# A change to a kernel

A Trainium2 kernel in raw Bass. Each change is traced through the code before it is run; then its result is given, and at the end why.

## The inputs

The reference program's inputs, by name, type and shape:

~~~text
x: float32 [8, 256, 160]
ctx_2048: float32 [8, 512, 256]
fside_S_0: float32 [256]
L0_xattn_Wq: float32 [160, 160]
L0_xattn_Wk: float32 [256, 160]
L0_xattn_Wv: float32 [256, 160]
L0_xattn_Wk_ip: float32 [256, 160]
L0_xattn_Wv_ip: float32 [256, 160]
L0_xattn_Wout: float32 [160, 160]
L0_xattn_bout: float32 [160]
L1_xattn_Wq: float32 [160, 160]
L1_xattn_Wk: float32 [160, 256]
L1_xattn_Wv: float32 [160, 256]
L1_xattn_Wk_ip: float32 [160, 256]
L1_xattn_Wv_ip: float32 [160, 256]
L1_xattn_Wo: float32 [160, 160]
L1_xattn_bo: float32 [160]
~~~

## The kernel

This version passes the check below. Parts that the changes do not touch are left out, as marked.

~~~python
from contextlib import ExitStack
import concourse.bass as bass
from concourse import mybir
F32 = mybir.dt.float32
BF16 = mybir.dt.bfloat16
ACT = mybir.ActivationFunctionType
ALU = mybir.AluOpType
AX = mybir.AxisListType.X
B, S, C, CD, L, T = 8, 256, 160, 256, 512, 77
H = 20
D = C // H
SCALE = float(D) ** -0.5
SEM_SCALE = 0.5
P = 128
LAYERS = 2
ITEMS = LAYERS * B
HG = 4
NG = H // HG
QT = S // P
KC = L // P
PARTS = 3
STACK = PARTS * PARTS * D
MROW = 96
MR = 2 * PARTS
KROWS = MROW + MR
RING = 10
FUSED = 4
VW = 32
IPC = 9
class Signal:
    def __init__(self, sem, per, unit=1):
        self.sem, self.per, self.unit = sem, per, unit
    def start(self, eng):
        eng.sem_inc(self.sem, self.per * self.unit)
# ... lines 35 to 45 stand in the diff
        def sb(name, shape, dt=F32):
            return ctx.enter_context(nc.sbuf_tensor(name, shape, dt))
        def sem(name):
            return ctx.enter_context(nc.semaphore(name))
        wkt = sb("wkt", [P, 2, 3 * P])
        wki = sb("wki", [P, 2, 3 * P])
        wvt = sb("wvt", [P, 2, LAYERS * C])
        wvi = sb("wvi", [P, 2, LAYERS * C])
        wq_sb = sb("wq_sb", [P, LAYERS, 2, 2 * P])
        wo_sb = sb("wo_sb", [P, LAYERS, NG, C])
# ... lines 56 to 64 stand in the diff
        qt32 = sb("qt32", [P, 2, S])
        gram = sb("gram", [T, L])
        e_txt = sb("e_txt", [P, QT, T])
# ... lines 68 to 70 left out
        ks = sb("ks", [P, NG, HG, L], BF16)
        qs = sb("qs", [P, NG, HG, S], BF16)
        vals = sb("vals", [P, LAYERS, B, KC + 1, C])
        vtile = sb("vtile", [P, NG, KC, HG, VW])
        probs = sb("probs", [P, RING, KC * S])
        sem_q = sb("sem_q", [P, QT, L - T])
        sem_k = sb("sem_k", [P, PARTS, KC * S], BF16)
        fused = sb("fused", [P, FUSED, L - T], BF16)
        mx = sb("mx", [P, NG, QT, 2, HG])
        mres = sb("mres", [P, QT, 2, HG])
# ... lines 81 to 87 stand in the diff
        q_parts = sb("q_parts", [P, PARTS, 2 * S], BF16)
        q_rest = sb("q_rest", [P, 2 * S])
        UNITS = ["k0", "krem", "q", "k1", "s0", "s1"]
# ... lines 91 to 95 left out
        bank = [ctx.enter_context(nc.psum_tensor(f"bank{i}", [P, 512], F32)) for i in range(2)]
        sc = [ctx.enter_context(nc.psum_tensor(f"by_key{i}", [P, 2, 512], F32)) for i in range(2)]
        pv_bank = ctx.enter_context(nc.psum_tensor("pv_bank", [P, 512], F32))
# ... lines 99 to 106 stand in the diff
        waited_dve = sem("waited_dve")
# ... lines 108 to 119 stand in the diff
        m_split = Signal(sem("m_split"), 4 * NG)
        m_turned = Signal(sem("m_turned"), NG)
        m_row_out = Signal(sem("m_row_out"), NG)
        m_row_in = Signal(sem("m_row_in"), HG * NG, 16)
        s_ready = Signal(sem("s_ready"), H)
        probs_ready = Signal(sem("probs_ready"), H)
        v_placed = Signal(sem("v_placed"), NG)
        pv_ready = Signal(sem("pv_ready"), NG)
# ... lines 128 to 137 stand in the diff
        y_stored = Signal(sem("y_stored"), 2, 16)
        q1_mm = Signal(sem("q1_mm"), 1)
        q1_hi = Signal(sem("q1_hi"), 1)
# ... lines 141 to 159 stand in the diff
        block = ctx.enter_context(nc.Block())
        def passes(item):
            def run(eng):
                for layer in range(LAYERS):
                    n0 = layer * B
                    item(n0, layer)
                    with eng.Fori(n0 + 1, n0 + B - 1) as n:
                        item(n, layer)
                    item(n0 + B - 1, layer)
# ... lines 169 to 209 stand in the diff
                        if load_next:
                            sp.wait_ge(products.sem, products.at(b, pe_job["v4"]))
                            load_batch(b + 1)
                        sp.wait_ge(dve_prep.sem, dve_prep.at(b, dve_job["semq1"]))
                        sp.dma_start(sem_q_dram[b], sem_q[:, :, :]).then_inc(sem_q_stored.sem, 16)
                    sp.wait_ge(split_done.sem, split_done.at(b, 2 * u + 2))
                    done = unit_stored[u].sem
                    src = parts[u]
# ... lines 218 to 223 stand in the diff
                            dst = k_stack[int(name[1]), b, r, :, 0:P, :]
                            sp.dma_start(dst.rearrange("i c k -> c i k"), src).then_inc(done, 16)
                        elif name == "krem":
                            for layer in range(LAYERS):
                                dst = k_stack[layer, b, r, :, P:C, :]
                                sp.dma_start(dst.rearrange("i c k -> c i k"),
                                             src[layer * CT:(layer + 1) * CT]).then_inc(done, 16)
                        else:
                            dst = q_stack[0, b, :, r, 0:P, :]
# ... lines 233 to 243 stand in the diff
                sp.dma_start(ks[0:STACK, g, :, :], k_stack[layer, b].rearrange(
                    "j i (d h) k -> (j i d) h k", d=D)[:, HG * g:HG * g + HG, :]).then_inc(kq_in[g].sem, 16)
# ... lines 246 to 258 left out
            def item(n, layer):
                b = n - layer * B
                edge = isinstance(n, int)
                last_of_layer = edge and b == B - 1
                nxt = None if edge and n == ITEMS - 1 else ((1, 0) if last_of_layer else (layer, b + 1))
                for g in range(NG):
# ... lines 265 to 270 stand in the diff
                            sp.wait_ge(q1_stored.sem, q1_stored.at(nxt[1], 6))
                        load_kq(*nxt, g - 1)
# ... lines 273 to 298 left out
            def store_y(n, layer):
                sp.wait_ge(y_ready.sem, y_ready.at(n, 2))
                dst = (x1_dram if layer == 0 else out)[n - layer * B]
# ... lines 302 to 305 left out
            sp.wait_ge(y_stored.sem, y_stored.at(ITEMS - 1, 2))
        @block.gpsimd
# ... lines 308 to 317 stand in the diff
                    pool.wait_ge(unit_stored[u].sem, unit_stored[u].at(b, 0))
                    pool.sem_inc(waited_pool, 1)
                    pool.tensor_copy(parts[u][:, 1, :], rest[u]).then_inc(split_done.sem, 1)
# ... lines 321 to 331 left out
            def split_max(n, g):
# ... lines 333 to 344 left out
                pool.wait_ge(m_split.sem, m_split.at(n, at + 2))
                pool.sem_inc(waited_pool, 1)
# ... lines 347 to 362 stand in the diff
            for g in range(NG - 1):
                place_values(0, 0, 0, g)
            split_max(0, 0)
            def item(n, layer):
                b = n - layer * B
                edge = isinstance(n, int)
                last_of_layer = edge and b == B - 1
                nxt = None if edge and n == ITEMS - 1 else ((1, 0) if last_of_layer else (layer, b + 1))
                for g in range(NG):
# ... lines 372 to 379 left out
                    if g >= 2 and nxt is not None:
                        pool.wait_ge(pv_ready.sem, pv_ready.at(n, g - 1))
                        place_values(n + 1, *nxt, g - 2)
                    if g == NG - 1 and nxt is not None:
# ... lines 384 to 392 stand in the diff
                        pool.sem_inc(waited_pool, 1)
                        pool.tensor_copy(q_parts[:, 1, :], q_rest[:, :]).then_inc(q1_split.sem, 1)
                        pool.wait_ge(q1_split.sem, q1_split.at(n - 1, 1))
# ... lines 396 to 407 stand in the diff
                        "v2": ("d", "s1_r", 0), "txt": ("d", "k0_r", 1), "v3": ("d", "krem_r", 1),
                        "v4": ("d", "q_r", 1), "pT": ("d", "k1_r", 1), "semq0": ("a", "gram", 1),
                        "semq1": ("a", "v0", 1), "s0": ("a", "v1", 1), "s1": ("a", "v2", 1)}[name]
                sig, jobs = (act_prep, act_job) if last[0] == "a" else (dve_prep, dve_job)
# ... lines 412 to 417 stand in the diff
                    free_bank(b, name)
                    for w, ks_ in ((wkt, slice(0, T)), (wki, slice(T, L))):
                        for a in range(2):
                            mm = pe.matmul(o[:, ks_], w[:, a, cols], ctx_sb[:, a, ks_],
                                           start=(a == 0), stop=(a == 1))
                    done(mm)
                def values(i):
                    name = f"v{i}"
                    o = pbank[(pe_job[name] - 1) % 8][:, 0:LAYERS * C]
                    free_bank(b, name)
                    w = wvt if i == 0 else wvi
                    c = max(i - 1, 0)
                    for a in range(2):
                        mm = pe.matmul(o, ctx_sb[:, a, c * P:(c + 1) * P], w[:, a, :],
                                       start=(a == 0), stop=(a == 1))
                    done(mm)
                pe.wait_ge(ctx_in.sem, ctx_in.at(b, 2))
# ... lines 435 to 440 stand in the diff
                    pe.matmul(o[:, m, :], wq_sb[:, 0, 0, m * P:(m + 1) * P], x_sb[:, 0, :], start=True, stop=False)
                    mm = pe.matmul(o[:, m, :], wq_sb[0:CT, 0, 1, m * P:(m + 1) * P], x_sb[0:CT, 1, :],
# ... lines 443 to 467 left out
                pe.wait_ge(act_prep.sem, act_prep.at(b, act_job["pT"]))
# ... lines 469 to 472 left out
                for h in range(2):
                    free_bank(b, f"s{h}")
                    for c in range(2):
                        k = 2 * h + c
                        mm = pe.matmul(pbank[6 + h][:, c * S:(c + 1) * S], gram[:, k * P:(k + 1) * P],
                                       pT_txt[:, :], start=True, stop=True)
                    done(mm)
# ... lines 480 to 541 stand in the diff
                for m in range(2):
                    o = misc[:, m * S:(m + 1) * S]
                    pe.matmul(o, wq_sb[:, 1, 0, m * P:(m + 1) * P], y_sb[:, 0, :], start=True, stop=False)
                    mm = pe.matmul(o, wq_sb[0:CT, 1, 1, m * P:(m + 1) * P], y_sb[0:CT, 1, :],
# ... lines 546 to 577 stand in the diff
                        if g == 2 and q1_here(n, layer):
                            pe.wait_ge(q1_rest.sem, q1_rest.at(n - 1, 1))
# ... lines 580 to 599 stand in the diff
                    mm = pe.matmul(misc[0:c1 - c0, m * S:(m + 1) * S], wo_sb[:, 1, g, c0:c1],
                                   hs[:, g, :], start=(g == 0), stop=(g == NG - 1))
            mm.then_inc(y_mm.sem, 1)
        @block.scalar
# ... lines 604 to 610 stand in the diff
                    return pbank[(pe_job[name] - 1) % 8]
                def copy(name, dst, src, **kw):
                    return act.activation(dst, src, kw.pop("func", ACT.Copy), **kw).then_inc(act_prep.sem, 1)
# ... lines 614 to 616 left out
                def values(i):
                    act.wait_ge(products.sem, products.at(b, pe_job[f"v{i}"]))
                    keep = {"scale": rows_sb[:, i:i + 1]} if i < 2 else {}
                    copy("v", vals[:, :, bass.ds(b, 1), i, :].rearrange("p l a c -> p (l a) c"),
                         bank_of(f"v{i}")[:, 0:LAYERS * C].rearrange("p (l c) -> p l c", l=LAYERS), **keep)
# ... lines 622 to 632 left out
                act.wait_ge(products.sem, products.at(b, pe_job["gram"]))
# ... lines 634 to 640 left out
                for i in range(3, 5):
                    values(i)
                act.wait_ge(products.sem, products.at(b, pe_job["pT"]))
# ... lines 644 to 659 stand in the diff
                act.activation(mrow[:, :], misc[0:MR * HG, :].bitcast(BF16)[:, 0:S], ACT.Copy)\
                    .then_inc(m_row_out.sem, 1)
            def copy_pv(n, g):
                act.wait_ge(pv_ready.sem, pv_ready.at(n, g + 1))
                act.wait_ge(hs_ready.sem, hs_ready.at(n, g))
                act.activation(pv_sb[:, :], pv_bank[:, 0:S], ACT.Copy).then_inc(pv_copied.sem, 1)
            take_m_rows(0, 0)
# ... lines 667 to 674 stand in the diff
                        copy_pv(n - 1, NG - 1)
                    if g < NG - 1:
# ... lines 677 to 684 stand in the diff
                        act.activation(q_parts[:, 0, :], misc[:, :], ACT.Copy).then_inc(q1_hi.sem, 1)
            passes(item)(act)
            copy_pv(ITEMS - 1, NG - 1)
        @block.vector
# ... lines 689 to 695 stand in the diff
                def take_rest(u):
                    name = UNITS[u]
                    dve.wait_ge(act_prep.sem, act_prep.at(b, act_job[name + "_hi"]))
# ... lines 699 to 708 left out
                dve.wait_ge(act_prep.sem, act_prep.at(b, act_job["e1"]))
# ... lines 710 to 714 left out
                dve.wait_ge(sem_q_stored.sem, sem_q_stored.at(b, 0))
                for t in range(QT):
                    dve.wait_ge(products.sem, products.at(b, pe_job[f"semq{t}"]))
# ... lines 718 to 743 stand in the diff
                dve.wait_ge(y_stored.sem, y_stored.at(n, 0))
                for m, rows in enumerate((P, CT)):
                    dve.scalar_tensor_tensor(out=y_sb[0:rows, m, :], in0=misc[0:rows, m * S:(m + 1) * S],
# ... lines 747 to 769 stand in the diff
                        dve.wait_ge(q1_hi.sem, q1_hi.at(n - 1, 1))
                        dve.wait_ge(q1_split.sem, q1_split.at(n - 1, 0))
                        dve.tensor_tensor(q_rest[:, :], misc[:, :], q_parts[:, 0, :], ALU.subtract)\
# ... lines 773 to 778 stand in the diff
           L1_xattn_Wv_ip, L1_xattn_Wo, L1_xattn_bo):
    import numpy as np
# ... lines 781 to 798 left out
    kind = np.zeros((MR, L), f)
    kind[:PARTS, :T] = -1
    kind[PARTS:, T:] = -1
    ones = np.zeros((P, KC, VW), f)
# ... lines 803 to 819 stand in the diff
        "wv_ip": np.concatenate([np.asarray(L0_xattn_Wv_ip), np.asarray(L1_xattn_Wv_ip).T], axis=1),
        "wq": wq,
        "wo": np.stack([by_value_rows(L0_xattn_Wout), by_value_rows(np.asarray(L1_xattn_Wo).T)]),
        "bo": np.stack([np.asarray(L0_xattn_bout), np.asarray(L1_xattn_bo)]),
# ... lines 824 to 830 stand in the diff
    nc = bacc.Bacc("TRN2", target_bir_lowering=False, num_devices=1)
    args = [nc.dram_tensor(k, v.shape, mybir.dt.from_np(v.dtype), kind="ExternalInput").ap()
# ... lines 833 to 837 left out
~~~

## The check

Each version is built for the chip and then run in the instruction-level simulator with its race detector on. The run must end, and the outputs must be finite and agree with the reference within bounds. A version can fail by a data race, a semaphore race, a deadlock, NaN or inf, wrong values, a read of memory that it has not written, or a refusal by the build. The simulator fills memory that was never written with NaN and refuses most reads of bytes that still belong to an earlier tile.

## Change 1, to the kernel above

~~~diff
--- before.py
+++ after.py
@@ -35,11 +35,12 @@
     def at(self, turn, count):
         return turn * (self.per * self.unit) + (self.per + count) * self.unit
 def build(nc, xT, ctxT, mask, wk_text, wk_ip, wv_text, wv_ip, wq, wo, bo,
-          ident, key_kind, value_ones, den_of, first_rows, out):
+          ident, key_kind, value_ones, den_pick, first_rows, out):
     k_stack = nc.dram_tensor("k_stack", (LAYERS, B, PARTS, PARTS, D * H, L), BF16, kind="Internal").ap()
     q_stack = nc.dram_tensor("q_stack", (LAYERS, B, PARTS, PARTS, D * H, S), BF16, kind="Internal").ap()
     sem_q_dram = nc.dram_tensor("sem_q_dram", (B, P, QT, L - T), F32, kind="Internal").ap()
     sem_k_dram = nc.dram_tensor("sem_k_dram", (B, P, PARTS, KC * S), BF16, kind="Internal").ap()
+    sem_k32_dram = nc.dram_tensor("sem_k32_dram", (B, P, KC * S), F32, kind="Internal").ap()
     x1_dram = nc.dram_tensor("x1_dram", (B, C, S), F32, kind="Internal").ap()
     CT = C - P
     with ExitStack() as ctx:
@@ -56,9 +57,9 @@
         bo_sb = sb("bo_sb", [P, LAYERS, 2])
         id_f = sb("id_f", [P, P])
         id_b = sb("id_b", [P, P], BF16)
-        den_sb = sb("den_sb", [P, P])
+        pick_sb = sb("pick_sb", [P, 2 * HG])
         rows_sb = sb("rows_sb", [P, 2])
-        mask_sb = sb("mask_sb", [P, S])
+        mask_sb = sb("mask_sb", [P, LAYERS, QT])
         ctx_sb = sb("ctx_sb", [P, 2, L])
         x_sb = sb("x_sb", [P, 2, S])
         kt32 = sb("kt32", [P, 2, T])
@@ -81,7 +82,9 @@
         mpart = sb("mpart", [P, QT, 2, PARTS, HG], BF16)
         mrow = sb("mrow", [MR * HG, S], BF16)
         pv_sb = sb("pv_sb", [P, S])
-        inv = sb("inv", [P, S])
+        inv = sb("inv", [P, QT, HG, 2])
+        inv_wide = sb("inv_wide", [P, QT, HG, VW])
+        sem_k32 = sb("sem_k32", [P, KC * S])
         hs = sb("hs", [P, NG, S])
         res = sb("res", [P, 2, S])
         y_sb = sb("y_sb", [P, 2, S])
@@ -99,8 +102,10 @@
         misc = ctx.enter_context(nc.psum_tensor("misc", [P, 512], F32))
         pbank = [sc[0][:, 0, :], sc[0][:, 1, :], sc[1][:, 0, :], sc[1][:, 1, :],
                  bank[0][:, :], bank[1][:, :], pv_bank[:, :], misc[:, :]]
-        consts_in = sem("consts_in")
+        keys_in = sem("keys_in")
+        weights_in = sem("weights_in")
         init_done = sem("init_done")
+        gram_zeroed = sem("gram_zeroed")
         kinds_in = sem("kinds_in")
         id_b_ready = sem("id_b_ready")
         waited_pool = sem("waited_pool")
@@ -108,12 +113,13 @@
         ctx_in = Signal(sem("ctx_in"), 2, 16)
         x_in = Signal(sem("x_in"), 2, 16)
         products = Signal(sem("products"), 16)
-        act_prep = Signal(sem("act_prep"), 18)
+        act_prep = Signal(sem("act_prep"), 20)
         dve_prep = Signal(sem("dve_prep"), 13)
         split_done = Signal(sem("split_done"), 12)
         unit_stored = [Signal(sem(f"stored_{u}"), k, 16) for u, k in zip(UNITS, (3, 6, 6, 3, 1, 1))]
         sem_q_stored = Signal(sem("sem_q_stored"), 1, 16)
-        prep_signals = [ctx_in, x_in, products, act_prep, dve_prep, split_done, sem_q_stored, *unit_stored]
+        sem_k32_stored = Signal(sem("sem_k32_stored"), 1, 16)
+        prep_signals = [ctx_in, x_in, products, act_prep, dve_prep, split_done, sem_q_stored, sem_k32_stored, *unit_stored]
         kq_in = [Signal(sem(f"kq_in{g}"), 2, 16) for g in range(NG)]
         a_ready = Signal(sem("a_ready"), 2 * H)
         a_taken = Signal(sem("a_taken"), 2 * H)
@@ -128,10 +134,12 @@
         pv_copied = Signal(sem("pv_copied"), NG)
         den_ready = Signal(sem("den_ready"), NG)
         inv_ready = Signal(sem("inv_ready"), NG)
-        hs_unmasked = Signal(sem("hs_unmasked"), NG)
+        inv_widened = Signal(sem("inv_widened"), NG)
+        scale_ready = Signal(sem("scale_ready"), NG)
+        s_added = Signal(sem("s_added"), 2 * NG)
         hs_ready = Signal(sem("hs_ready"), NG)
         sem_q_in = Signal(sem("sem_q_in"), 1, 16)
-        sem_k_in = Signal(sem("sem_k_in"), 1, 16)
+        sem_k_in = Signal(sem("sem_k_in"), 2, 16)
         res_in = Signal(sem("res_in"), 2, 16)
         y_mm = Signal(sem("y_mm"), 1)
         y_ready = Signal(sem("y_ready"), 2)
@@ -141,19 +149,19 @@
         q1_rest = Signal(sem("q1_rest"), 1)
         q1_split = Signal(sem("q1_split"), 2)
         q1_stored = Signal(sem("q1_stored"), 6, 16)
-        pe_signals = [a_ready, m_turned, s_ready, pv_ready, den_ready, y_mm, q1_mm, products]
+        pe_signals = [a_ready, m_turned, s_ready, pv_ready, den_ready, scale_ready, y_mm, q1_mm, products]
         act_signals = [act_prep, m_row_out, probs_ready, pv_copied, q1_hi]
-        dve_signals = [dve_prep, a_taken, inv_ready, y_ready, q1_rest]
-        pool_signals = [split_done, m_split, v_placed, hs_unmasked, hs_ready, q1_split]
-        dma_signals = [ctx_in, x_in, *unit_stored, sem_q_stored, *kq_in, m_row_in, sem_q_in, sem_k_in,
+        dve_signals = [dve_prep, a_taken, s_added, inv_ready, hs_ready, y_ready, q1_rest]
+        pool_signals = [split_done, m_split, v_placed, inv_widened, q1_split]
+        dma_signals = [ctx_in, x_in, *unit_stored, sem_q_stored, sem_k32_stored, *kq_in, m_row_in, sem_q_in, sem_k_in,
                        res_in, y_stored, q1_stored]
-        N_CONST = 7 + 5 * LAYERS + HG
+        N_WEIGHTS = 6 + 5 * LAYERS
         pe_job = {n: i + 1 for i, n in enumerate(
             ["k0", "krem", "q", "k1", "gram", "v0", "v1", "v2",
              "txt", "v3", "v4", "pT", "semq0", "semq1", "s0", "s1"])}
         act_job = {n: i + 1 for i, n in enumerate(
             ["k0_32", "k0_hi", "krem_32", "krem_hi", "q_32", "q_hi", "k1_hi", "gram", "v0", "v1", "v2",
-             "e0", "e1", "v3", "v4", "pT", "s0_hi", "s1_hi"])}
+             "e0", "e1", "v3", "v4", "pT", "s0_32", "s0_hi", "s1_32", "s1_hi"])}
         dve_job = {n: i + 1 for i, n in enumerate(
             ["k0_r", "krem_r", "q_r", "k1_r", "max", "nmax", "rsum", "p0", "p1", "semq0", "semq1",
              "s0_r", "s1_r"])}
@@ -169,41 +177,37 @@
             return run
         def q1_here(n, layer):
             return (layer == 0 and not (isinstance(n, int) and n == 0)) or (isinstance(n, int) and n == B)
+        def made(layer, j):
+            return (2, 1, 4, 3)[j] if layer == 0 else j + 1
         def y_here(n):
             return not (isinstance(n, int) and n == 0)
         @block.sync
         def _(sp):
             for s in dma_signals:
                 s.start(sp)
-            def const(dst, src):
-                sp.dma_start(dst, src).then_inc(consts_in, 16)
-            const(wkt[:, :, :], wk_text.rearrange("(a p) c -> p a c", p=P))
-            const(wki[:, :, :], wk_ip.rearrange("(a p) c -> p a c", p=P))
+            def load_batch(b):
+                sp.dma_start(ctx_sb[:, 0, :], ctxT[b, 0:P, :]).then_inc(ctx_in.sem, 16)
+                sp.dma_start(ctx_sb[:, 1, :], ctxT[b, P:CD, :]).then_inc(ctx_in.sem, 16)
+                sp.dma_start(x_sb[:, 0, :], xT[b, 0:P, :]).then_inc(x_in.sem, 16)
+                sp.dma_start(x_sb[0:CT, 1, :], xT[b, P:C, :]).then_inc(x_in.sem, 16)
+            def const(dst, src, arrived=weights_in):
+                sp.dma_start(dst, src).then_inc(arrived, 16)
+            const(wkt[:, :, :], wk_text.rearrange("(a p) c -> p a c", p=P), keys_in)
+            const(wki[:, :, :], wk_ip.rearrange("(a p) c -> p a c", p=P), keys_in)
+            load_batch(0)
             for layer in range(LAYERS):
                 const(wq_sb[:, layer, 0, :], wq[layer, 0:P, :])
                 const(wq_sb[0:CT, layer, 1, :], wq[layer, P:C, :])
             const(wvt[:, :, :], wv_text.rearrange("(a p) c -> p a c", p=P))
             const(wvi[:, :, :], wv_ip.rearrange("(a p) c -> p a c", p=P))
             const(id_f[:, :], ident)
-            const(den_sb[:, :], den_of)
             const(rows_sb[:, :], first_rows)
+            const(pick_sb[:, :], den_pick)
             for layer in range(LAYERS):
                 const(wo_sb[:, layer, :, :], wo[layer])
                 const(bo_sb[:, layer, 0:1], bo[layer, 0:P].rearrange("(p a) -> p a", a=1))
                 const(bo_sb[0:CT, layer, 1:2], bo[layer, P:C].rearrange("(p a) -> p a", a=1))
-            sp.wait_ge(init_done, 4)
-            for j in range(HG):
-                const(mask_sb[VW * j + IPC:VW * j + IPC + D, :],
-                      mask.rearrange("(a s) -> a s", a=1).broadcast_to((D, S)))
-            for g in range(NG):
-                for j in range(HG):
-                    sp.dma_start(ks[MROW:KROWS, g, j, :], key_kind).then_inc(kinds_in, 16)
-                    sp.dma_start(vtile[:, g, :, j, :], value_ones).then_inc(kinds_in, 16)
-            def load_batch(b):
-                sp.dma_start(ctx_sb[:, 0, :], ctxT[b, 0:P, :]).then_inc(ctx_in.sem, 16)
-                sp.dma_start(ctx_sb[:, 1, :], ctxT[b, P:CD, :]).then_inc(ctx_in.sem, 16)
-                sp.dma_start(x_sb[:, 0, :], xT[b, 0:P, :]).then_inc(x_in.sem, 16)
-                sp.dma_start(x_sb[0:CT, 1, :], xT[b, P:C, :]).then_inc(x_in.sem, 16)
+            const(mask_sb[:, 0, :], mask)
             def store_batch(b, load_next):
                 for u, name in enumerate(UNITS):
                     if name == "s0":
@@ -218,6 +222,8 @@
                     if name in ("s0", "s1"):
                         h = int(name[1])
                         sp.dma_start(sem_k_dram[b, :, :, h * L:(h + 1) * L], src).then_inc(done, 16)
+                        if name == "s1":
+                            sp.dma_start(sem_k32_dram[b], sem_k32[:, :]).then_inc(sem_k32_stored.sem, 16)
                         continue
                     for r in range(PARTS):
                         if name in ("k0", "k1"):
@@ -233,11 +239,15 @@
                             sp.dma_start(dst.rearrange("j c k -> c j k"), src[:, :, 0:S]).then_inc(done, 16)
                             dst = q_stack[0, b, :, r, P:C, :]
                             sp.dma_start(dst.rearrange("j c k -> c j k"), src[0:CT, :, S:2 * S]).then_inc(done, 16)
-            load_batch(0)
             with sp.Fori(0, B - 1) as b:
                 store_batch(b, True)
             store_batch(B - 1, False)
-            for s in (*unit_stored, sem_q_stored):
+            sp.wait_ge(init_done, 4)
+            for g in range(NG):
+                for j in range(HG):
+                    sp.dma_start(ks[MROW:KROWS, g, j, :], key_kind).then_inc(kinds_in, 16)
+                    sp.dma_start(vtile[:, g, :, j, :], value_ones).then_inc(kinds_in, 16)
+            for s in (*unit_stored, sem_q_stored, sem_k32_stored):
                 sp.wait_ge(s.sem, s.at(B - 1, s.per))
             sp.wait_ge(kinds_in, 2 * H * 16)
             def load_kq(layer, b, g):
@@ -265,6 +275,8 @@
                     if g == 0 and layer == 0:
                         sp.wait_ge(s_ready.sem, s_ready.at(n, 0))
                         sp.dma_start(sem_k[:, :, :], sem_k_dram[b]).then_inc(sem_k_in.sem, 16)
+                        sp.wait_ge(s_added.sem, s_added.at(n, 0))
+                        sp.dma_start(sem_k32[:, :], sem_k32_dram[b]).then_inc(sem_k_in.sem, 16)
                     if g >= 1 and nxt is not None:
                         sp.wait_ge(s_ready.sem, s_ready.at(n, HG * g))
                         if g == 1 and nxt[0] == 1:
@@ -308,10 +320,11 @@
         def _(pool):
             for s in pool_signals:
                 s.start(pool)
-            pool.memset(mask_sb[:, :], 1.0).then_inc(init_done, 1)
+            pool.memset(mask_sb[:, 1, :], 1.0).then_inc(init_done, 1)
+            pool.memset(gram[:, 0:T], 0.0).then_inc(gram_zeroed, 1)
             pool.memset(ks[:, :, :, :], 0.0).then_inc(init_done, 1)
             pool.memset(qs[:, :, :, :], 0.0).then_inc(init_done, 1)
-            pool.memset(gram[:, 0:T], 0.0).then_inc(init_done, 1)
+            pool.memset(inv_wide[:, :, :, :], 0.0).then_inc(init_done, 1)
             with pool.Fori(0, B) as b:
                 for u, name in enumerate(UNITS):
                     pool.wait_ge(dve_prep.sem, dve_prep.at(b, dve_job[name + "_r"]))
@@ -347,16 +360,16 @@
                 pool.tensor_copy(part(1), r1).then_inc(s, 1)
                 pool.wait_ge(m_split.sem, m_split.at(n, at + 3))
                 pool.tensor_tensor(part(2), r1, part(1), ALU.subtract).then_inc(s, 1)
-            def normalise(n, layer, g):
+            def widen(n, layer, g):
                 pool.wait_ge(inv_ready.sem, inv_ready.at(n, g + 1))
-                pool.wait_ge(y_mm.sem, y_mm.at(n, 0))
-                pool.tensor_tensor(hs[:, g, :], pv_sb[:, :], inv[:, :], ALU.mult)\
-                    .then_inc((hs_unmasked if layer == 0 else hs_ready).sem, 1)
-                if layer == 0:
-                    pool.wait_ge(hs_unmasked.sem, hs_unmasked.at(n, g + 1))
-                    pool.wait_ge(consts_in, N_CONST * 16)
-                    pool.tensor_tensor(hs[:, g, :], hs[:, g, :], mask_sb[:, :], ALU.mult)\
-                        .then_inc(hs_ready.sem, 1)
+                pool.wait_ge(scale_ready.sem, scale_ready.at(n, g))
+                pool.sem_inc(waited_pool, 1)
+                shape = (P, QT, HG, IPC)
+                pool.tensor_copy(inv_wide[:, :, :, 0:IPC], inv[:, :, :, 0:1].broadcast_to(shape))
+                pool.tensor_tensor(inv_wide[:, :, :, IPC:2 * IPC], inv[:, :, :, 1:2].broadcast_to(shape),
+                                   mask_sb[:, layer, :].rearrange("p (t a b) -> p t a b", a=1, b=1)
+                                   .broadcast_to(shape), ALU.mult).then_inc(inv_widened.sem, 1)
+            pool.wait_ge(weights_in, N_WEIGHTS * 16)
             for s in (act_prep,):
                 pool.wait_ge(s.sem, s.at(B - 1, act_job["s1_hi"]))
             pool.wait_ge(kinds_in, 2 * H * 16)
@@ -384,9 +397,9 @@
                         pool.wait_ge(pv_ready.sem, pv_ready.at(n, NG - 1))
                         place_values(n + 1, *nxt, NG - 2)
                     if g > 0:
-                        normalise(n, layer, g - 1)
+                        widen(n, layer, g - 1)
                     elif not (edge and n == 0):
-                        normalise(n - 1, 0 if edge and n == B else layer, NG - 1)
+                        widen(n - 1, 0 if edge and n == B else layer, NG - 1)
                     if g == 1 and q1_here(n, layer):
                         pool.wait_ge(q1_rest.sem, q1_rest.at(n - 1, 1))
                         pool.wait_ge(q1_stored.sem, q1_stored.at(n - 1, 0))
@@ -396,12 +409,12 @@
                         pool.tensor_tensor(q_parts[:, 2, :], q_rest[:, :], q_parts[:, 1, :],
                                            ALU.subtract).then_inc(q1_split.sem, 1)
             passes(item)(pool)
-            normalise(ITEMS - 1, 1, NG - 1)
+            widen(ITEMS - 1, 1, NG - 1)
         @block.tensor
         def _(pe):
             for s in pe_signals:
                 s.start(pe)
-            pe.wait_ge(consts_in, N_CONST * 16)
+            pe.wait_ge(keys_in, 2 * 16)
             def free_bank(b, name):
                 last = {"k0": ("a", "e1", 0), "krem": ("a", "v3", 0), "q": ("a", "v4", 0), "k1": ("a", "pT", 0),
                         "gram": ("d", "semq0", 0), "v0": ("d", "semq1", 0), "v1": ("d", "s0_r", 0),
@@ -412,6 +425,7 @@
                 pe.wait_ge(sig.sem, sig.at(b, jobs[last[1]] - (0 if last[2] else sig.per)))
             def done(mm):
                 mm.then_inc(products.sem, 1)
+            pe.wait_ge(gram_zeroed, 1)
             with pe.Fori(0, B) as b:
                 def keys(name, cols):
                     o = pbank[(pe_job[name] - 1) % 8]
@@ -435,6 +449,7 @@
                 keys("k0", slice(0, P))
                 keys("krem", slice(2 * P, 3 * P))
                 free_bank(b, "q")
+                pe.wait_ge(weights_in, N_WEIGHTS * 16)
                 pe.wait_ge(x_in.sem, x_in.at(b, 2))
                 o = pbank[2].rearrange("p (a s) -> p a s", a=2)
                 for m in range(2):
@@ -480,62 +495,78 @@
             pe.wait_ge(dve_prep.sem, dve_prep.at(B - 1, dve_prep.per))
             pe.wait_ge(act_prep.sem, act_prep.at(B - 1, act_prep.per))
             pe.wait_ge(id_b_ready, 1)
-            def by_query(n, g, j):
-                if j == 0:
+            def by_query(n, g, i):
+                if i == 0:
                     pe.wait_ge(kq_in[g].sem, kq_in[g].at(n, 2))
-                for t in range(QT):
-                    i = 2 * HG * g + 2 * j + t
-                    pe.wait_ge(a_taken.sem, a_taken.at(n, i - 1))
-                    pe.matmul(bank[t][:, :], qs[0:MROW, g, j, t * P:(t + 1) * P], ks[0:MROW, g, j, :],
-                              start=True, stop=True).then_inc(a_ready.sem, 1)
+                j, t = divmod(i, QT)
+                pe.wait_ge(a_taken.sem, a_taken.at(n, 2 * HG * g + i - 1))
+                pe.matmul(bank[t][:, :], qs[0:MROW, g, j, t * P:(t + 1) * P], ks[0:MROW, g, j, :],
+                          start=True, stop=True).then_inc(a_ready.sem, 1)
             def by_key(n, layer, g, j):
                 h = HG * g + j
                 o = sc[j % 2]
-                if j == 0:
+                here = layer == 0 and j % 2 == 0
+                if made(layer, j) == 1:
                     pe.wait_ge(m_row_in.sem, m_row_in.at(n, HG * (g + 1)))
-                    if g == 0 and layer == 0:
-                        pe.wait_ge(sem_k_in.sem, sem_k_in.at(n, 1))
-                pe.wait_ge(probs_ready.sem, probs_ready.at(n, h - 1))
+                if g == 0 and here and j == 0:
+                    pe.wait_ge(sem_k_in.sem, sem_k_in.at(n, 2))
+                if layer == 0 and j % 2:
+                    pe.wait_ge(s_added.sem, s_added.at(n, 2 * g + j // 2))
+                else:
+                    pe.wait_ge(probs_ready.sem, probs_ready.at(n, h - 1))
                 for half_ in range(2):
                     for c in range(2):
                         k = 2 * half_ + c
                         mm = pe.matmul(o[:, half_, c * S:(c + 1) * S], ks[0:KROWS, g, j, k * P:(k + 1) * P],
-                                       qs[0:KROWS, g, j, :], start=(layer == 1 or c == 0), stop=(layer == 1),
-                                       skip_group_check=(layer == 0))
-                    if layer == 0:
+                                       qs[0:KROWS, g, j, :], start=(not here or c == 0), stop=not here,
+                                       skip_group_check=here)
+                    if here:
                         for i in range(PARTS):
                             mm = pe.matmul(o[:, half_, :], id_b[:, :], sem_k[:, i, half_ * L:(half_ + 1) * L],
                                            start=False, stop=(i == PARTS - 1), skip_group_check=True)
                 mm.then_inc(s_ready.sem, 1)
-            def times_values(n, g):
-                pe.wait_ge(probs_ready.sem, probs_ready.at(n, HG * (g + 1)))
-                pe.wait_ge(inv_ready.sem, inv_ready.at(n, g))
-                pe.wait_ge(v_placed.sem, v_placed.at(n, g + 1))
-                for c in range(KC):
+            def times_values(n, g, chunks):
+                if 0 in chunks:
+                    pe.wait_ge(probs_ready.sem, probs_ready.at(n, HG * (g + 1)))
+                    pe.wait_ge(hs_ready.sem, hs_ready.at(n, g))
+                    pe.wait_ge(v_placed.sem, v_placed.at(n, g + 1))
+                for c in chunks:
                     for j in range(HG):
                         mm = pe.matmul(pv_bank[VW * j:VW * (j + 1), 0:S], vtile[:, g, c, j, :],
                                        probs[:, (HG * g + j) % RING, c * S:(c + 1) * S],
                                        start=(c == 0), stop=(c == KC - 1))
-                mm.then_inc(pv_ready.sem, 1)
+                if KC - 1 in chunks:
+                    mm.then_inc(pv_ready.sem, 1)
             def denominators(n, g):
                 pe.wait_ge(pv_copied.sem, pv_copied.at(n, g + 1))
-                pe.matmul(pv_bank[:, S:2 * S], den_sb[:, :], pv_sb[:, :], start=True, stop=True)\
-                    .then_inc(den_ready.sem, 1)
-            def turn_max(n, g, after=None):
+                for t in range(QT):
+                    mm = pe.matmul(pv_bank[:, S + t * 2 * HG:S + (t + 1) * 2 * HG], pv_sb[:, t * P:(t + 1) * P],
+                                   pick_sb[:, :], start=True, stop=True)
+                mm.then_inc(den_ready.sem, 1)
+            def turn_inverses(n, g):
+                pe.wait_ge(inv_widened.sem, inv_widened.at(n, g + 1))
+                for t in range(QT):
+                    mm = pe.transpose(pv_bank[:, S + t * P:S + (t + 1) * P],
+                                      inv_wide[:, t, :, :].rearrange("p h r -> p (h r)"), id_f[:, :])
+                mm.then_inc(scale_ready.sem, 1)
+            def turn_max(n, g):
                 pe.wait_ge(m_split.sem, m_split.at(n, 4 * (g + 1)))
                 pe.wait_ge(m_row_out.sem, m_row_out.at(n, g))
                 for t in range(QT):
                     mm = pe.transpose(misc[0:MR * HG, :].bitcast(BF16)[:, t * P:(t + 1) * P],
                                       mpart[:, t, :, :, :].rearrange("p a b c -> p (a b c)"), id_b[:, :])
                 mm.then_inc(m_turned.sem, 1)
-            def project_out(n, layer):
-                pe.wait_ge(hs_ready.sem, hs_ready.at(n, NG))
-                pe.wait_ge(m_row_out.sem, m_row_out.at(n + 1, 2))
-                for m, (c0, c1) in enumerate(((0, P), (P, C))):
-                    for g in range(NG):
-                        mm = pe.matmul(misc[0:c1 - c0, m * S:(m + 1) * S], wo_sb[:, layer, g, c0:c1],
-                                       hs[:, g, :], start=(g == 0), stop=(g == NG - 1))
-                mm.then_inc(y_mm.sem, 1)
+            def project_out(n, layer, steps):
+                if 0 in steps:
+                    pe.wait_ge(hs_ready.sem, hs_ready.at(n, NG))
+                    pe.wait_ge(m_row_out.sem, m_row_out.at(n + 1, 2))
+                for step in steps:
+                    m, g = divmod(step, NG)
+                    c0, c1 = ((0, P), (P, C))[m]
+                    mm = pe.matmul(misc[0:c1 - c0, m * S:(m + 1) * S], wo_sb[:, layer, g, c0:c1],
+                                   hs[:, g, :], start=(g == 0), stop=(g == NG - 1))
+                if 2 * NG - 1 in steps:
+                    mm.then_inc(y_mm.sem, 1)
             def project_q1(n):
                 pe.wait_ge(y_ready.sem, y_ready.at(n, 2))
                 pe.wait_ge(m_row_out.sem, m_row_out.at(n + 1, 3))
@@ -546,32 +577,39 @@
                                    start=False, stop=True)
                 mm.then_inc(q1_mm.sem, 1)
             for g in range(2):
-                for j in range(HG):
-                    by_query(0, g, j)
+                for i in range(QT * HG):
+                    by_query(0, g, i)
             turn_max(0, 0)
             def item(n, layer):
-                b = n - layer * B
                 edge = isinstance(n, int)
                 final = edge and n == ITEMS - 1
+                heads = (1, 0, 3, 2) if layer == 0 else (0, 1, 2, 3)
                 for g in range(NG):
                     ahead = (n, g + 2) if g + 2 < NG else (None if final else (n + 1, g + 2 - NG))
                     before = (n, g - 1) if g > 0 else (None if edge and n == 0 else (n - 1, NG - 1))
-                    def a(j):
+                    def a(i):
                         if ahead is not None:
-                            by_query(*ahead, j)
+                            by_query(*ahead, i)
+                    def values(*chunks):
+                        if before:
+                            times_values(*before, chunks)
                     if g == 0:
                         a(0)
+                        values(0, 1)
                         a(1)
-                        if before:
-                            times_values(*before)
-                        by_key(n, layer, g, 0)
-                        by_key(n, layer, g, 1)
+                        values(2, 3)
+                        by_key(n, layer, g, heads[0])
+                        a(2)
+                        by_key(n, layer, g, heads[1])
                     else:
-                        by_key(n, layer, g, 0)
+                        by_key(n, layer, g, heads[0])
                         a(0)
-                        by_key(n, layer, g, 1)
+                        by_key(n, layer, g, heads[1])
                         a(1)
-                        times_values(*before)
+                        values(0, 1)
+                        a(2)
+                        values(2, 3)
+                    a(3)
                     if g < NG - 1:
                         if g == 1 and y_here(n):
                             pe.wait_ge(y_ready.sem, y_ready.at(n - 1, 2))
@@ -580,20 +618,29 @@
                         turn_max(n, g + 1)
                     elif not final:
                         turn_max(n + 1, 0)
-                    by_key(n, layer, g, 2)
-                    a(2)
+                    by_key(n, layer, g, heads[2])
+                    a(4)
                     if before:
                         denominators(*before)
-                    by_key(n, layer, g, 3)
-                    a(3)
+                    by_key(n, layer, g, heads[3])
+                    a(5)
+                    if before:
+                        turn_inverses(*before)
+                    a(6)
                     if g == 0 and y_here(n):
-                        project_out(n - 1, 0 if edge and n == B else layer)
+                        out_layer = 0 if edge and n == B else layer
+                        project_out(n - 1, out_layer, range(0, NG))
+                        a(7)
+                        project_out(n - 1, out_layer, range(NG, 2 * NG))
+                    else:
+                        a(7)
                     if g == 1 and q1_here(n, layer):
                         project_q1(n - 1)
             passes(item)(pe)
             n = ITEMS - 1
-            times_values(n, NG - 1)
+            times_values(n, NG - 1, range(KC))
             denominators(n, NG - 1)
+            turn_inverses(n, NG - 1)
             pe.wait_ge(hs_ready.sem, hs_ready.at(n, NG))
             for m, (c0, c1) in enumerate(((0, P), (P, C))):
                 for g in range(NG):
@@ -604,7 +651,7 @@
         def _(act):
             for s in act_signals:
                 s.start(act)
-            act.wait_ge(consts_in, N_CONST * 16)
+            act.wait_ge(weights_in, N_WEIGHTS * 16)
             act.activation(id_b[:, :], id_f[:, :], ACT.Copy).then_inc(id_b_ready, 1)
             with act.Fori(0, B) as b:
                 def bank_of(name):
@@ -644,16 +691,22 @@
                 copy("pT", pT_txt[:, :], bank_of("pT")[0:T, 0:S])
                 for h in range(2):
                     act.wait_ge(products.sem, products.at(b, pe_job[f"s{h}"]))
+                    act.wait_ge(sem_k32_stored.sem, sem_k32_stored.at(b, 0))
+                    copy("s32", sem_k32[:, h * L:(h + 1) * L], bank_of(f"s{h}"))
                     high_part(4 + h)
             for s in unit_stored:
                 act.wait_ge(s.sem, s.at(B - 1, s.per))
             act.wait_ge(split_done.sem, split_done.at(B - 1, split_done.per))
-            def exponentials(n, g, j):
+            def exponentials(n, layer, g, j):
                 h = HG * g + j
-                act.wait_ge(s_ready.sem, s_ready.at(n, h + 1))
-                act.wait_ge(pv_ready.sem, pv_ready.at(n, (h - RING) // HG + 1))
-                act.activation(probs[:, h % RING, :], sc[j % 2][:, :, :].rearrange("p a b -> p (a b)"),
-                               ACT.Exp, scale=SCALE).then_inc(probs_ready.sem, 1)
+                if layer == 0 and j % 2:
+                    act.wait_ge(s_added.sem, s_added.at(n, 2 * g + j // 2 + 1))
+                    src = probs[:, h % RING, :]
+                else:
+                    act.wait_ge(s_ready.sem, s_ready.at(n, HG * g + made(layer, j)))
+                    act.wait_ge(pv_ready.sem, pv_ready.at(n, (h - RING) // HG + 1))
+                    src = sc[j % 2][:, :, :].rearrange("p a b -> p (a b)")
+                act.activation(probs[:, h % RING, :], src, ACT.Exp, scale=SCALE).then_inc(probs_ready.sem, 1)
             def take_m_rows(n, g):
                 act.wait_ge(m_turned.sem, m_turned.at(n, g + 1))
                 act.wait_ge(m_row_in.sem, m_row_in.at(n, HG * g))
@@ -667,8 +720,8 @@
             def item(n, layer):
                 edge = isinstance(n, int)
                 for g in range(NG):
-                    exponentials(n, g, 0)
-                    exponentials(n, g, 1)
+                    exponentials(n, layer, g, 0)
+                    exponentials(n, layer, g, 1)
                     if g > 0:
                         copy_pv(n, g - 1)
                     elif not (edge and n == 0):
@@ -677,8 +730,8 @@
                         take_m_rows(n, g + 1)
                     elif not (edge and n == ITEMS - 1):
                         take_m_rows(n + 1, 0)
-                    exponentials(n, g, 2)
-                    exponentials(n, g, 3)
+                    exponentials(n, layer, g, 2)
+                    exponentials(n, layer, g, 3)
                     if g == 1 and q1_here(n, layer):
                         act.wait_ge(q1_mm.sem, q1_mm.at(n - 1, 1))
                         act.wait_ge(q1_stored.sem, q1_stored.at(n - 1, 0))
@@ -689,7 +742,7 @@
         def _(dve):
             for s in dve_signals:
                 s.start(dve)
-            dve.wait_ge(consts_in, N_CONST * 16)
+            dve.wait_ge(weights_in, N_WEIGHTS * 16)
             with dve.Fori(0, B) as b:
                 def bank_of(name):
                     return pbank[(pe_job[name] - 1) % 8]
@@ -718,26 +771,39 @@
                     dve.tensor_copy(sem_q[:, t, :], bank_of(f"semq{t}")[:, 0:L - T]).then_inc(dve_prep.sem, 1)
                 for u in range(4, 6):
                     take_rest(u)
-            def maxima(n, layer, g, j):
-                if layer == 0 and g == 0 and j == 0:
+            def maxima(n, layer, g, i):
+                j, t = divmod(i, QT)
+                if layer == 0 and g == 0 and i == 0:
                     dve.wait_ge(sem_q_in.sem, sem_q_in.at(n, 1))
-                for t in range(QT):
-                    i = 2 * HG * g + 2 * j + t
-                    dve.wait_ge(a_ready.sem, a_ready.at(n, i + 1))
-                    dve.tensor_reduce(mx[:, g, t, 0, j:j + 1], bank[t][:, 0:T], AX, ALU.max)
-                    if layer == 0:
-                        dve.wait_ge(a_taken.sem, a_taken.at(n, i + 1 - FUSED))
-                        dve.sem_inc(waited_dve, 1)
-                        dve.tensor_tensor_reduce(fused[:, i % FUSED, :], bank[t][:, T:L], sem_q[:, t, :], 1.0,
-                                                 -3.0e38, ALU.add, ALU.max, mx[:, g, t, 1, j:j + 1])\
-                            .then_inc(a_taken.sem, 1)
-                    else:
-                        dve.tensor_reduce(mx[:, g, t, 1, j:j + 1], bank[t][:, T:L], AX, ALU.max)\
-                            .then_inc(a_taken.sem, 1)
+                i += 2 * HG * g
+                dve.wait_ge(a_ready.sem, a_ready.at(n, i + 1))
+                dve.tensor_reduce(mx[:, g, t, 0, j:j + 1], bank[t][:, 0:T], AX, ALU.max)
+                if layer == 0:
+                    dve.wait_ge(a_taken.sem, a_taken.at(n, i + 1 - FUSED))
+                    dve.sem_inc(waited_dve, 1)
+                    dve.tensor_tensor_reduce(fused[:, i % FUSED, :], bank[t][:, T:L], sem_q[:, t, :], 1.0,
+                                             -3.0e38, ALU.add, ALU.max, mx[:, g, t, 1, j:j + 1])\
+                        .then_inc(a_taken.sem, 1)
+                else:
+                    dve.tensor_reduce(mx[:, g, t, 1, j:j + 1], bank[t][:, T:L], AX, ALU.max)\
+                        .then_inc(a_taken.sem, 1)
             def invert(n, g):
                 dve.wait_ge(den_ready.sem, den_ready.at(n, g + 1))
-                dve.wait_ge(hs_ready.sem, hs_ready.at(n, g))
-                dve.reciprocal(inv[:, :], pv_bank[:, S:2 * S]).then_inc(inv_ready.sem, 1)
+                dve.wait_ge(inv_widened.sem, inv_widened.at(n, g))
+                dve.reciprocal(inv[:, :, :, :].rearrange("p t h k -> p (t h k)"),
+                               pv_bank[:, S:S + QT * 2 * HG]).then_inc(inv_ready.sem, 1)
+            def normalise(n, g):
+                dve.wait_ge(scale_ready.sem, scale_ready.at(n, g + 1))
+                dve.tensor_tensor(hs[:, g, :], pv_sb[:, :], pv_bank[:, S:2 * S], ALU.mult)\
+                    .then_inc(hs_ready.sem, 1)
+            def add_semantic(n, g, j):
+                h = HG * g + j
+                if g == 0 and j == 1:
+                    dve.wait_ge(sem_k_in.sem, sem_k_in.at(n, 2))
+                dve.wait_ge(s_ready.sem, s_ready.at(n, HG * g + made(0, j)))
+                dve.wait_ge(pv_ready.sem, pv_ready.at(n, (h - RING) // HG + 1))
+                dve.tensor_tensor(probs[:, h % RING, :], sc[1][:, :, :].rearrange("p a b -> p (a b)"),
+                                  sem_k32[:, :], ALU.add).then_inc(s_added.sem, 1)
             def finish(n, layer):
                 dve.wait_ge(y_mm.sem, y_mm.at(n, 1))
                 dve.wait_ge(res_in.sem, res_in.at(n, 2))
@@ -747,23 +813,31 @@
                                              scalar=bo_sb[0:rows, layer, m:m + 1], in1=res[0:rows, m, :],
                                              op0=ALU.add, op1=ALU.add).then_inc(y_ready.sem, 1)
             for g in range(2):
-                for j in range(HG):
-                    maxima(0, 0, g, j)
+                for i in range(QT * HG):
+                    maxima(0, 0, g, i)
             def item(n, layer):
                 edge = isinstance(n, int)
                 final = edge and n == ITEMS - 1
                 next_layer = 1 if edge and n == B - 1 else layer
                 for g in range(NG):
                     ahead = (n, layer, g + 2) if g + 2 < NG else (None if final else (n + 1, next_layer, g + 2 - NG))
-                    for j in range(HG - 1):
-                        if ahead is not None:
-                            maxima(*ahead, j)
-                    if g > 0:
-                        invert(n, g - 1)
-                    elif not (edge and n == 0):
-                        invert(n - 1, NG - 1)
-                    if ahead is not None:
-                        maxima(*ahead, HG - 1)
+                    before = (n, g - 1) if g > 0 else (None if edge and n == 0 else (n - 1, NG - 1))
+                    def a(*which):
+                        for i in which:
+                            if ahead is not None:
+                                maxima(*ahead, i)
+                    a(0)
+                    if layer == 0:
+                        add_semantic(n, g, 1)
+                    a(1, 2, 3, 4)
+                    if layer == 0:
+                        add_semantic(n, g, 3)
+                    if before:
+                        invert(*before)
+                    a(5, 6)
+                    if before:
+                        normalise(*before)
+                    a(7)
                     if g == 0 and y_here(n):
                         finish(n - 1, 0 if edge and n == B else layer)
                     if g == 1 and q1_here(n, layer):
@@ -773,6 +847,7 @@
                             .then_inc(q1_rest.sem, 1)
             passes(item)(dve)
             invert(ITEMS - 1, NG - 1)
+            normalise(ITEMS - 1, NG - 1)
             finish(ITEMS - 1, 1)
 def kernel(x, ctx_2048, fside_S_0, L0_xattn_Wq, L0_xattn_Wk, L0_xattn_Wv, L0_xattn_Wk_ip, L0_xattn_Wv_ip,
            L0_xattn_Wout, L0_xattn_bout, L1_xattn_Wq, L1_xattn_Wk, L1_xattn_Wv, L1_xattn_Wk_ip,
@@ -803,17 +878,17 @@
     ones[:T, 0, D] = 1
     ones[T:, 0, IPC + D] = 1
     ones[:, 1:, IPC + D] = 1
-    den_of = np.zeros((P, P), f)
-    for m in range(P):
-        r = m % VW
-        den_of[m - r + (IPC + D if IPC <= r <= IPC + D else D), m] = 1
+    den_pick = np.zeros((P, HG, 2), f)
+    for h in range(HG):
+        den_pick[VW * h + D, h, 0] = 1
+        den_pick[VW * h + IPC + D, h, 1] = 1
     first_rows = np.zeros((P, 2), f)
     first_rows[:T, 0] = 1
     first_rows[T:, 1] = 1
     arrays = {
         "xT": np.asarray(x).transpose(0, 2, 1),
         "ctxT": np.asarray(ctx_2048).transpose(0, 2, 1),
-        "mask": np.asarray(fside_S_0),
+        "mask": np.asarray(fside_S_0).reshape(QT, P).T,
         "wk_text": side_by_side(L0_xattn_Wk, np.asarray(L1_xattn_Wk).T),
         "wk_ip": side_by_side(L0_xattn_Wk_ip, np.asarray(L1_xattn_Wk_ip).T),
         "wv_text": np.concatenate([np.asarray(L0_xattn_Wv), np.asarray(L1_xattn_Wv).T], axis=1),
@@ -824,7 +899,7 @@
         "ident": np.eye(P, dtype=f),
         "key_kind": kind.astype(mybir.dt.np(BF16)),
         "value_ones": ones,
-        "den_of": den_of,
+        "den_pick": den_pick.reshape(P, 2 * HG),
         "first_rows": first_rows,
     }
     arrays = {k: np.ascontiguousarray(v) for k, v in arrays.items()}
~~~

### Trace

1. The diff, in order.
 - Arguments: `den_of` becomes `den_pick`; new DRAM `sem_k32_dram`.
 - SBUF: `pick_sb`, `mask_sb [P,2,2]`, `inv [P,2,4,2]`, `inv_wide [P,2,4,32]`, `sem_k32 [P,1024]`; `den_sb` goes.
 - Semaphores: `keys_in`, `weights_in`, `gram_zeroed`, `sem_k32_stored`, `inv_widened`, `scale_ready`, `s_added`. `act_prep` goes to 20, `sem_k_in` to 2.
 - SP: loads reordered, key and value kinds loaded after the batches, `sem_k32` stored and reloaded.
 - Pool: `normalise` becomes `widen`.
 - PE: heads in order 1,0,3,2 in layer 0, values split in chunks, narrow denominators, `turn_inverses` into `pv_bank`, `project_out` in two halves.
 - ACT: `s32` copies, odd heads exponentiated in place in `probs`.
 - DVE: maxima per tile, `add_semantic`, `normalise`.
 - Host: `den_pick` and a transposed mask.

2. Start counts. `weights_in`: wq 4, wvt, wvi, ident, rows, pick 5, wo and bo 6, mask 1, together 16. `N_WEIGHTS = 6 + 5 * LAYERS` is 16. `keys_in` gets two DMAs and PE waits for 32. `init_done` still gets four: mask row 1, `ks`, `qs`, `inv_wide`. `gram` has its own semaphore, which PE takes before the loop. The counts meet.

3. Does the early start of ACT let it write under the `ks`/`qs` memsets, which it formerly waited for through `consts_in`? `parts` is declared in left-out lines. In the old code the zeros of rows 72 to 95 and the early `vtile` ones had to survive the whole preparation, so `parts` cannot lie in those tensors. SP itself waits `init_done` 4 before the kind DMAs and `load_kq`, and Pool writes `vtile` only after `kinds_in`. Closed.

4. Space. New less old: 4096+1024+64+16+32 against 1024+1024+512, so +2672 bytes per partition. The full total has left-out tensors and cannot be formed.

5. Preparation counts. The new jobs are numbered 17 to 20, after every ACT job named in `free_bank`, so its counts hold. `take_rest` waits for `s0_hi` = 18, which includes `s0_32` on a strict FIFO engine, so the bank is released after both ACT reads. ACT rewrites `sem_k32` after `sem_k32_stored.at(b, 0)`: 16 at b=0 (the start value), 32 at b=1, the previous store. SP stores after `split_done.at(b, 12)`, which follows `s1_hi`. SP at the end waits 7*16+32 = 144 = 16+8*16.

6. Head order. `made(0,j)` is 2,1,4,3, and PE issues 1,0,3,2. `add_semantic(n,g,1)` waits for 4g+1 and j=3 for 4g+3; exponentials j=0 waits for 4g+2 and j=2 for 4g+4. All agree. Reuse of `sc[1]`: j=1 waits `s_added.at(n,2g)`, j=3 `2g+1`, the previous adds. Reuse of `sc[0]`: j=2 waits for `probs_ready` 4g+1, head 0 taken. At n=8, layer 1, j=1 waits for `probs_ready.at(8,0)`, which includes item 7 entire and so its adds. `m_row_in` is waited on at the head with `made == 1`.

7. `probs` slots. DVE now writes slot h%10 first. Head 4g+3 needs `pv_ready` count (4g-7)//4+1 = g-1, groups through g-2, and the slot's last head 4g-7 lies in group g-2. For g=0, j=1 the target is count -2, below the start value. ACT omits that wait for odd j, but `s_added` carries it. The in-place Exp is elementwise at equal addresses.

8. `sem_k32` reload. SP waits `s_added.at(n,0)`, all of the previous item's adds, and at n=0 only the start value 10. Both DMAs share `sem_k_in`, and each waiter wants the full two. The next pair is issued after `s_ready.at(n+1,0)`; PE cannot get there without `s_added`, so DVE has passed its own wait. No partial count is met.

9. Could the reordered queues deadlock? Group g≥1 of layer 0. PE: k1, a0, k0, a1, v01, a2, v23, a3, turn_max, k3, a4, den, k2, a5, turn_inverses, a6, a7. DVE: a0, add1, a1–a4, add3, invert, a5, a6, normalise, a7. PE a(i) needs maxima through i-2: a3 needs maxima 1, after add1, whose k1 is issued. k3 needs add1. DVE add3 follows a4, issued after k3. Invert needs `den_ready`, PE needs `pv_copied`, and ACT's copy follows exp1, which needs only add1. `turn_inverses` needs Pool's widen, which needs invert; that comes before DVE a5. PE a6 needs only maxima 4. Pool's earlier `place_values` waits are for groups already multiplied. No cycle.

10. Group 0. `project_out` waits `hs_ready.at(n,NG)`, from a normalise that follows maxima 6, and PE has issued a6. DVE then needs a7, between the halves, and `finish` follows it. The halves: m=0 has all five groups finished before m=1 starts in `misc`. At the tail, invert, widen, turn, normalise and the final product follow one another.

11. `pv_bank`. Values write columns 0–255 after `hs_ready.at(n,g)`, so the last normalise read is over. Denominators follow `pv_copied`; the reciprocal follows `den_ready`; the transposes follow `inv_widened`, hence the reciprocal; normalise follows `scale_ready`. PE therefore never writes the bank while ACT or DVE reads it. Each `first_mm` in it comes when no sum is open, apart from values in distinct quadrants, which the Trainium skill states are independent.

12. The removed `y_mm` wait: does `hs` get overwritten while `project_out` reads it? `normalise(n,0)` stands in DVE group 1, after `finish(n-1)` in group 0, which waits `y_mm.at(n-1,1)`, the same value as `y_mm.at(n,0)`. Program order on DVE closes it. `pv_sb` is rewritten only after `hs_ready`. `inv` waits for `inv_widened`, and `inv_wide` for `scale_ready`.

13. Legality. Normalise and `add_semantic` each take one PSUM input, as the Trainium skill requires of VectorE. Pool touches only SBUF. Its broadcast operands have three free dims, within a three-dimensional pattern. The fp32 transpose writes fp32. Pool's first copy has no increment, but each Q7 core does its share of both instructions in turn on its own partitions, so the second's completion covers it.

14. Values. Denominator product: [query, 8], columns (h,k), picking rows 32h+8 and 32h+17. The reciprocal keeps (t,h,k). `inv_wide` rows 0–8 take text, 9–17 image times mask, 18–31 the zeros from memset. Transposed, row 32h+r matches `pv_sb`. The mask, reshaped (2,128) and transposed, puts query t*128+p at [p,t]; layer 1 reads ones. Row 17 now carries the mask too, but it is only the denominator row. `sem_k32` uses the same k*S+query order as `sc`.

15. Weighing: no fault appears. The riskiest new access is DVE's write of `hs` without the old wait, closed by `dve.wait_ge(y_mm.sem, y_mm.at(n, 1))` in `finish`. Residual doubt is in left-out lines: `high_part`, further uses of removed names, and the total space. The forecast is a pass.

Verdict before the run: it passes the check (chance of passing: 77 in 100).

### Result

The version passed the check.

## Why change 1 passed

A near version failed with a data race:

~~~text
RaceCondition: Single-core race (core 0)
READ(gram) without proper synchronization with prior op WRITE(gram) which is Pool instruction #6, but this READ is only synchronized with Pool instructions through #4.
Prior Instruction I-941 :  PL Memset out=[dt.float32@gram_set:[[512, 77], [1, 77]]] mode=Const constant=0  update:S[init_done]++1
Current Instruction I-2062 :  PE Matmult wait:S[act_prep]>=R[PE_tmp_2059] out=[dt.float32@pv_bank_set:[[512, 128], [1, 256]]] in=[dt.float32@pT_txt_set:[[256, 77], [1, 256]], dt.float32@gram_set:[[512, 77], [1, 128]]] start_tensor_calc=True stop_tensor_calc=True tile_size=(128, 128) tile_position=(0, 0) 
~~~

From that version to this one:

~~~diff
--- before.py
+++ after.py
@@ -106,4 +106,5 @@
         weights_in = sem("weights_in")
         init_done = sem("init_done")
+        gram_zeroed = sem("gram_zeroed")
         kinds_in = sem("kinds_in")
         id_b_ready = sem("id_b_ready")
@@ -242,5 +243,5 @@
                 store_batch(b, True)
             store_batch(B - 1, False)
-            sp.wait_ge(init_done, 5)
+            sp.wait_ge(init_done, 4)
             for g in range(NG):
                 for j in range(HG):
@@ -321,5 +322,5 @@
                 s.start(pool)
             pool.memset(mask_sb[:, 1, :], 1.0).then_inc(init_done, 1)
-            pool.memset(gram[:, 0:T], 0.0).then_inc(init_done, 1)
+            pool.memset(gram[:, 0:T], 0.0).then_inc(gram_zeroed, 1)
             pool.memset(ks[:, :, :, :], 0.0).then_inc(init_done, 1)
             pool.memset(qs[:, :, :, :], 0.0).then_inc(init_done, 1)
@@ -425,4 +426,5 @@
             def done(mm):
                 mm.then_inc(products.sem, 1)
+            pe.wait_ge(gram_zeroed, 1)
             with pe.Fori(0, B) as b:
                 def keys(name, cols):
@@ -833,7 +835,8 @@
                     if before:
                         invert(*before)
-                    a(5, 6, 7)
+                    a(5, 6)
                     if before:
                         normalise(*before)
+                    a(7)
                     if g == 0 and y_here(n):
                         finish(n - 1, 0 if edge and n == B else layer)
~~~

The risky place is `gram[:, 0:T]`, zeroed by Pool and read by PE. Before the change, `pe.wait_ge(consts_in, N_CONST * 16)` covered it: the mask loads counted in `consts_in` were issued only after `sp.wait_ge(init_done, 4)`, which included the gram memset. Change 1 takes the mask load out from behind that wait and lets PE start on `keys_in`, so the chain is gone. `pe.wait_ge(gram_zeroed, 1)` before the batch loop replaces it.

The near version still sent that memset to `init_done`, and only SP waited for it (`sp.wait_ge(init_done, 5)`, after the batches). The message names exactly this pair: memset I-941, updating `init_done`, and PE matmul I-2062, which reads `gram` columns 0 to 127 and waits only on `act_prep`; it was synchronized with Pool through #4, while the memset was #6. Only the first 77 columns come from the memset.

The deciding rule, from the message, is that a read of what another engine wrote needs a wait chain reaching the write. The architecture page agrees: engines synchronize only through semaphores.

On a chip. No chip run of this version is shown, and a pass in the simulator leaves that open.

The trace in hindsight. The forecast was right. Step 2 holds the deciding line, "`gram` has its own semaphore, which PE takes before the loop", but did not say which lost wait it replaces; the last step ranked `hs` as riskier.

Step 5, "The new jobs are numbered 17 to 20": the new ones are 17 and 19; `s0_hi` and `s1_hi` became 18 and 20. Step 7, "below the start value": true only for item 0. At item n the target is 5n+3 against a start of 5, a real wait for three groups of the previous item, which is what slot 1 needs after head 11.

Step 3 rested on left-out declarations of `parts`. The pass settles, for the simulator, that doubt and the unsummed space.

To carry over. When a broad start-up wait is split so that an engine can begin sooner, list each memset that the old wait covered through another queue, and find the new wait on every engine that reads or writes those bytes.
